# A change to a kernel

A Trainium2 kernel in raw Bass. Each change is traced through the code before it is run; then its result is given, and at the end why.

## The inputs

From the reference program:

~~~python
kernel_name = 'mk_prb_d1_jaxref_r8_7be27f'
_drawn_inputs = setup_inputs
def setup_inputs(seed: int=0):
    np.random.seed(seed)
    _w = jnp.asarray
    def _L0_attn_setup():
        import jax, jax.numpy as jnp
        import numpy as np
        N, L, D_IN, H, HD, D_OUT = (4, 256, 128, 16, 64, 128)
        DIM = H * HD
        key = jax.random.key(seed)
        ks = jax.random.split(key, 5)
        s_in = 1.0 / np.sqrt(D_IN)
        s_d = 1.0 / np.sqrt(DIM)
        return {'data': jax.random.normal(ks[0], (N, L, D_IN), jnp.float32), 'W_qkv': jax.random.uniform(ks[1], (D_IN, 3 * DIM), jnp.float32, -s_in, s_in), 'b_qkv': jax.random.uniform(ks[2], (3 * DIM,), jnp.float32, -s_in, s_in), 'W_out': jax.random.uniform(ks[3], (DIM, D_OUT), jnp.float32, -s_d, s_d), 'b_out': jax.random.uniform(ks[4], (D_OUT,), jnp.float32, -s_d, s_d)}
    _L0_attn_in = _L0_attn_setup()
    def _L0_ffn_setup():
        import jax, jax.numpy as jnp
        import numpy as np
        from jax import lax
        T, B, I, M, O = (32, 64, 128, 128, 128)
        def _xavier(key, shape):
            fan_out, fan_in = shape
            limit = float(np.sqrt(6.0 / (fan_in + fan_out)))
            return jax.random.uniform(key, shape, jnp.float32, -limit, limit)
        key = jax.random.key(seed)
        ks = jax.random.split(key, 9)
        x = jax.random.normal(ks[0], (T, B, I), jnp.float32)
        return {'x': x, 'wf': _xavier(ks[1], (M, I)), 'uf': _xavier(ks[2], (M, M)), 'bf': jnp.zeros((M,), jnp.float32), 'wi': _xavier(ks[3], (M, I)), 'ui': _xavier(ks[4], (M, M)), 'bi': jnp.zeros((M,), jnp.float32), 'wc': _xavier(ks[5], (M, I)), 'uc': _xavier(ks[6], (M, M)), 'bc': jnp.zeros((M,), jnp.float32), 'wo': _xavier(ks[7], (O, I)), 'uo': _xavier(ks[8], (O, M)), 'bo': jnp.zeros((O,), jnp.float32), 'in_c': jnp.zeros((M,), jnp.float32)}
    _L0_ffn_in = _L0_ffn_setup()
    _d = {'L0_attn_data': _L0_attn_in['data'], 'L0_attn_W_qkv': _L0_attn_in['W_qkv'], 'L0_attn_b_qkv': _L0_attn_in['b_qkv'], 'L0_attn_W_out': _L0_attn_in['W_out'], 'L0_attn_b_out': _L0_attn_in['b_out'], 'L0_ffn_wf': _L0_ffn_in['wf'], 'L0_ffn_uf': _L0_ffn_in['uf'], 'L0_ffn_bf': _L0_ffn_in['bf'], 'L0_ffn_wi': _L0_ffn_in['wi'], 'L0_ffn_ui': _L0_ffn_in['ui'], 'L0_ffn_bi': _L0_ffn_in['bi'], 'L0_ffn_wc': _L0_ffn_in['wc'], 'L0_ffn_uc': _L0_ffn_in['uc'], 'L0_ffn_bc': _L0_ffn_in['bc'], 'L0_ffn_wo': _L0_ffn_in['wo'], 'L0_ffn_uo': _L0_ffn_in['uo'], 'L0_ffn_bo': _L0_ffn_in['bo'], 'L0_ffn_in_c': _L0_ffn_in['in_c']}
    _x0 = _d['L0_attn_data']
    _d['L0_attn_data'] = jax.random.normal(jax.random.fold_in(jax.random.key(seed), 1), (8, 512, 128), dtype=_x0.dtype)
    del _x0
    return _d
def setup_inputs(seed=0):
    import zlib
    import numpy as np
    out = dict(_drawn_inputs(seed))
    spreads = {'L0_ffn_bf': (0.0, 0.736),
     'L0_ffn_bi': (0.0, 0.698),
     'L0_ffn_bc': (0.0, 0.1),
     'L0_ffn_bo': (0.0, 0.1),
     'L0_ffn_in_c': (0.0, 0.8)}
    factors = {'L0_attn_W_qkv': 3.775, 'L0_attn_b_out': 3.666}
    for name, (base, spread) in spreads.items():
        noise = np.random.default_rng([zlib.crc32(name.encode()), seed]).standard_normal(out[name].shape)
        drawn = base * np.exp(spread * noise) if base else spread * noise
        out[name] = jnp.asarray(drawn.astype(out[name].dtype))
    for name, factor in factors.items():
        out[name] = (out[name] * factor).astype(out[name].dtype)
    return out
~~~

## The kernel

This version passes the check below. Parts that the changes do not touch are left out, as marked.

~~~python
import concourse.bass as bass
from concourse import mybir
from contextlib import ExitStack
def build_block(nc, data, W_qkv, b_qkv, W_out, b_out, wf, uf, bf, wi, ui, bi, wc, uc, bc, wo, uo, bo, in_c, out):
    f32 = mybir.dt.float32
    f32r = mybir.dt.float32r
    ALU = mybir.AluOpType
    ACT = mybir.ActivationFunctionType
    AX = mybir.AxisListType
    P = 128
    N, L, D = data.shape
    DIM = W_qkv.shape[1] // 3
    PAIRS = DIM // P
    HD = P // 2
    TB = L // P
    SCALE = float(HD) ** -0.5
    EPS = 1e-5
    HALVES = 2
    BIASES = 3 * PAIRS + 6
    B_V, B_OUT, B_F, B_I, B_C, B_O, IN_C = 2 * PAIRS, 3 * PAIRS, 25, 26, 27, 28, 29
    OWN = [slice(0, HD), slice(HD, P)]
    AUX = [slice(0, 1), slice(HD, HD + 1)]
    W_PARTS = (2, 0, 1)
# ... lines 24 to 27 left out
    with ctx:
        def sb(name, shape, dt=f32):
            return ctx.enter_context(nc.sbuf_tensor(name, shape, dt))
        def sem(name):
            return ctx.enter_context(nc.semaphore(name))
# ... lines 33 to 38 left out
        XH = sb("XH", [P, N, L], f32r)
        XL = sb("XL", [P, N, L], f32r)
        WH = sb("WH", [P, 3 * DIM], f32r)
        WL = sb("WL", [P, 3 * DIM], f32r)
        WO = sb("WO", [P, PAIRS, D])
        VALL = sb("VALL", [P, TB, DIM])
        XSH = sb("XSH", [P, L], f32r)
        XSL = sb("XSL", [P, L], f32r)
        QH = sb("QH", [P, 4, L], f32r)
        QL = sb("QL", [P, 4, L], f32r)
        KH = sb("KH", [P, 4, L], f32r)
        KL = sb("KL", [P, 4, L], f32r)
        MROW = sb("MROW", [P, 2, L], f32r)
        ONEROW = sb("ONEROW", [P, P], f32r)
        PSUMK = sb("PSUMK", [P, 2, L])
        R16 = sb("R16", [P, L // 32])
        RD = sb("RD", [P, L])
        AT = sb("AT", [P, PAIRS, L])
        OT = sb("OT", [P, L])
        TI = sb("TI", [P, L])
        TG = sb("TG", [P, L])
        RES = sb("RES", [P, TB, D])
        gwH = sb("gwH", [P, 8, P], f32r)
        gwL = sb("gwL", [P, 8, P], f32r)
        DH = sb("DH", [P, L], f32r)
        DL = sb("DL", [P, L], f32r)
        NM = sb("NM", [P, 2 * TB])
        TM = sb("TM", [2 * TB, P])
        epst = sb("epst", [P, 1])
        x_all = probs[:, 1, :, :, :].rearrange("p a b l -> p (a b l)").rearrange("p (n b d) -> p n b d", n=N, d=D)
        rest = probs[:, 0, :, :, :].rearrange("p a b l -> p (a b l)")
        W_raw = rest[:, 0:3 * DIM]
        w_raw = rest[:, 3 * DIM:3 * DIM + 8 * P].rearrange("p (w i) -> p w i", w=8)
        xn = [AT[:, a, :].rearrange("p (b d) -> p b d", d=D) for a in (0, 1, 5, 6)]
        brow = AT[0:32, 2, 0:P]
        stats = AT[:, 3, 0:6 * N * TB].rearrange("p (n b c) -> p n b c", b=TB, c=6)
        mv = AT[:, 4, 0:2 * N * TB].rearrange("p (n b c) -> p n b c", b=TB, c=2)
        std = AT[:, 4, 2 * P:2 * P + N * TB].rearrange("p (n b) -> p n b", b=TB)
        rstd = AT[:, 4, 3 * P:3 * P + N * TB].rearrange("p (n b) -> p n b", b=TB)
        state, tf, ti, tg = OT[:, :], RES[:, :, :].rearrange("p b d -> p (b d)"), TI[:, :], TG[:, :]
        st = ctx.enter_context(nc.psum_tensor("st", [P, 2, 2, L], f32))
        mx = ctx.enter_context(nc.psum_tensor("mx", [P, 2, L], f32))
        pv = ctx.enter_context(nc.psum_tensor("pv", [P, L], f32))
        misc = ctx.enter_context(nc.psum_tensor("misc", [P, L], f32))
        first_v = [st[:, tb // 2, tb % 2, :] for tb in range(TB)]
        first_q, first_k = [pv[:, :], st[:, 0, 0, :], mx[:, 0, :]], [misc[:, :], st[:, 0, 1, :], mx[:, 1, :]]
        q_bank, k_bank = st[:, 0, 0, :], pv[:, :]
        GATES = (1, 2, 0)
        gate_banks = [st[:, 0, 1, :], st[:, 1, 0, :], mx[:, 1, :]]
        x_banks = [mx[:, 0, :], mx[:, 1, :]] + [st[:, 1, 0, :], st[:, 1, 1, :], pv[:, :], misc[:, :]] * 2
        w_banks = [st[:, 0, 1, :], st[:, 0, 0, :]]
        passed_sp = sem("passed_sp")
        ld_x0 = sem("ld_x0")
        ld_b, ld_x, ld_w, ld_wo = sem("ld_b"), sem("ld_x"), sem("ld_w"), sem("ld_wo")
        ld_W = [sem("ld_Wq"), sem("ld_Wk"), sem("ld_Wv")]
        id0, id1, ones_set, pads_set, eps_set = sem("id0"), sem("id1"), sem("ones_set"), sem("pads_set"), sem("eps_set")
        bias_tr, bias_col, bias_half, bias_fold, bias_fin = (sem("bias_tr"), sem("bias_col"), sem("bias_half"),
                                                             sem("bias_fold"), sem("bias_fin"))
        gw_tr, gw_hi, gw_lo = sem("gw_tr"), sem("gw_hi"), sem("gw_lo")
        bn_part, bn_done, std_done, rstd_done, xn_done, xt_done, xh_done, xl_done = (
            sem("bn_part"), sem("bn_done"), sem("std_done"), sem("rstd_done"), sem("xn_done"), sem("xt_done"),
            sem("xh_done"), sem("xl_done"))
        wh_done, wl_done = sem("wh_done"), sem("wl_done")
        state_done, state_hi, state_lo, gate_done, t_done, ab_done, h_done, ht_done = (
            sem("state_done"), sem("state_hi"), sem("state_lo"), sem("gate_done"), sem("t_done"), sem("ab_done"),
            sem("h_done"), sem("ht_done"))
        q_done, k_done, v_done, den_done, o_done, tr_done = (
            sem("q_done"), sem("k_done"), sem("v_done"), sem("den_done"), sem("o_done"), sem("tr_done"))
        st_done, mx_done, pv_done = sem("st_done"), sem("mx_done"), sem("pv_done")
        v_evac, q_hi, k_hi, exp_done, pv_evac, o_evac = (
            sem("v_evac"), sem("q_hi"), sem("k_hi"), sem("exp_done"),
            sem("pv_evac"), sem("o_evac"))
        q_lo, k_lo, red_done, max_turned, tm_done, den_used, r16_done, rd_done, out_done = (
# ... lines 112 to 115 left out
        d_xs, d_res, out_rows = sem("d_xs"), sem("d_res"), sem("out_rows")
        def wait(eng, s, value):
            if not (isinstance(value, int) and value <= 0):
                eng.wait_ge(s, value)
        def placed(n, s):
            return (4 * n + s // 2 + 1) * 32
        def batches(eng, step):
            step(0, True, False)
            with eng.Fori(1, N - 1) as n:
                step(n, False, False)
            step(N - 1, False, True)
        block = ctx.enter_context(nc.Block())
        @block.sync
        def _(sp):
# ... lines 130 to 140 left out
            def stage_x(n):
                sp.wait_ge(xl_done, 1 if isinstance(n, int) and n == 0 else N)
                sp.dma_start(XSH[:, :].bitcast(f32), XH[:, n, :].bitcast(f32)).then_inc(d_xs, 16)
                sp.dma_start(XSL[:, :].bitcast(f32), XL[:, n, :].bitcast(f32)).then_inc(d_xs, 16)
            def place_max(n, s):
                t = 8 * n + s
                sp.wait_ge(tm_done, t + 1)
                sp.sem_inc(passed_sp, 1)
                for h in range(2):
                    sp.dma_start(MROW[AUX[h], s % 2, :].bitcast(f32).rearrange("p (b j) -> p b j", j=P),
                                 TM[TB * h:TB * h + TB, :]).then_inc(d_m[s % 2], 16)
            stage_x(0)
            sp.wait_ge(pads_set, 4)
            place_max(0, 0)
            def step(n, first, last):
                for s in range(PAIRS):
                    if s == 0 and not first:
                        sp.wait_ge(state_lo, N + 1)
                        sp.dma_start(RES[:, :, :], data_t[:, n - 1, :, :]).then_inc(d_res, 16)
                    if s == 3 and not first:
                        sp.wait_ge(out_done, n)
                        sp.sem_inc(passed_sp, 1)
                        sp.dma_start(out_t[:, n - 1, :, :], RES[:, :, :]).then_inc(out_rows, 16)
                    if s == 7 and not first:
                        sp.wait_ge(out_rows, 16 * n)
                        sp.sem_inc(passed_sp, 1)
                    if not (last and s == 7):
                        place_max(n, s + 1)
                    if s == 4 and not last:
                        sp.wait_ge(v_done, 8 * n + 8)
                        sp.sem_inc(passed_sp, 1)
                        stage_x(n + 1)
# ... lines 173 to 178 left out
        def _(pool):
# ... lines 180 to 191 left out
            def lo_weights(order):
                i = W_PARTS[order]
                pool.wait_ge(wh_done, order + 1)
                nc.gpsimd.tensor_tensor(WL[:, i * DIM:(i + 1) * DIM], W_raw[:, i * DIM:(i + 1) * DIM],
                                        WH[:, i * DIM:(i + 1) * DIM], ALU.subtract).then_inc(wl_done, 1)
            for order in range(3):
                lo_weights(order)
            def normalise(t, s):
                pool.wait_ge(rd_done, t + 1)
                pool.wait_ge(pv_evac, t + 1)
                nc.gpsimd.tensor_tensor(AT[:, s % PAIRS, :], AT[:, s % PAIRS, :], RD[:, :], ALU.mult).then_inc(norm_done, 1)
            def first_sum(t, s):
                pool.wait_ge(exp_done, 4 * t + 2)
                wait(pool, den_done, t)
                e = probs[:, s % 2, :, :, :]
                nc.gpsimd.tensor_tensor(PSUMK[:, :, :], e[:, :, 0, :], e[:, :, 1, :], ALU.add).then_inc(sum_part, 1)
            def second_sum(t, s):
                pool.wait_ge(exp_done, 4 * t + 3)
                pool.wait_ge(sum_part, 2 * t + 1)
                nc.gpsimd.tensor_tensor(PSUMK[:, :, :], PSUMK[:, :, :], probs[:, s % 2, :, 2, :], ALU.add).then_inc(sum_part, 1)
            def third_sum(t, s):
                pool.wait_ge(exp_done, 4 * t + 4)
                pool.wait_ge(sum_part, 2 * t + 2)
                nc.gpsimd.tensor_tensor(PSUMK[:, :, :], PSUMK[:, :, :], probs[:, s % 2, :, 3, :], ALU.add).then_inc(sum_done, 1)
            def step(n, first, last):
                for s in range(PAIRS):
                    t = 8 * n + s
                    if not (first and s < 1):
                        first_sum(t - 1, s - 1)
                        second_sum(t - 1, s - 1)
                    if not (first and s < 2):
                        normalise(t - 2, s - 2)
                    if not (first and s < 1):
                        third_sum(t - 1, s - 1)
# ... lines 226 to 229 left out
        def _(act):
            act.wait_ge(bias_tr, 1)
            nc.scalar.copy(bcol[:, 0:BIASES], misc[:, 0:BIASES]).then_inc(bias_col, 1)
            def deviation(n0, n1):
                act.wait_ge(bn_done, TB * n1)
                act.wait_ge(eps_set, 1)
                nc.scalar.activation(std[:, n0:n1, :], mv[:, n0:n1, :, 1], ACT.Sqrt, bias=epst[:, :]).then_inc(std_done, 1)
            def hi_x(n):
                act.wait_ge(xt_done, n + 1)
                nc.scalar.copy(XH[:, n, :], x_banks[n]).then_inc(xh_done, 1)
            def hi_weights(order):
                i = W_PARTS[order]
                act.wait_ge(ld_W[i], 16)
                nc.scalar.copy(WH[:, i * DIM:(i + 1) * DIM], W_raw[:, i * DIM:(i + 1) * DIM]).then_inc(wh_done, 1)
            def tanh_gate(s, k):
                g = GATES[k]
                act.wait_ge(gate_done, 3 * s + k + 1)
                nc.scalar.activation((tf, ti, tg)[g], gate_banks[k], ACT.Tanh,
                                     bias=bcol[:, B_C:B_C + 1] if g == 2 else bhalf[:, g:g + 1],
                                     scale=1.0 if g == 2 else 0.5).then_inc(t_done, 1)
            def hi_state(step):
                act.wait_ge(state_done, step + 1)
                nc.scalar.copy(DH[:, :], state).then_inc(state_hi, 1)
            def tanh_h(n):
                act.wait_ge(h_done, n + 1)
                nc.scalar.activation(OT[:, :], mx[:, 1, :], ACT.Tanh, bias=bcol[:, B_O:B_O + 1]).then_inc(ht_done, 1)
            def hi_q(t, s, source=q_bank):
                act.wait_ge(q_done, t + 1)
                wait(act, st_done, 4 * t - 12)
                nc.scalar.activation(QH[:, s % 4, :], source, ACT.Identity,
                                     bias=bcol[:, s % PAIRS:s % PAIRS + 1]).then_inc(q_hi, 1)
            def hi_k(t, s, source=k_bank):
                act.wait_ge(k_done, t + 1)
                wait(act, st_done, 4 * t - 12)
                nc.scalar.activation(KH[:, s % 4, :], source, ACT.Identity,
                                     bias=bcol[:, PAIRS + s % PAIRS:PAIRS + s % PAIRS + 1]).then_inc(k_hi, 1)
            def evac_v(group, half, tb, source=misc):
                act.wait_ge(v_done, group + 1)
                nc.scalar.copy(VALL[:, tb, half * L:(half + 1) * L], source[:, :]).then_inc(v_evac, 1)
            def evac_pv(n, t, s):
                act.wait_ge(pv_done, t + 1)
                if s == 0:
                    wait(act, o_done, n)
                nc.scalar.copy(AT[:, s % PAIRS, :], pv[:, :]).then_inc(pv_evac, 1)
            def exps(t, s, u):
                act.wait_ge(st_done, 4 * t + u + 1)
                wait(act, pv_done, t - 1)
                if u == 3:
                    wait(act, sum_done, t - 1)
                else:
                    wait(act, sum_part, 2 * t - 2 - (1 if u < 2 else 0))
                nc.scalar.activation(probs[:, s % 2, :, u, :], st[:, u % 2, :, :], ACT.Exp,
                                     scale=SCALE).then_inc(exp_done, 1)
# ... lines 283 to 294 left out
            for n in range(2, N):
                hi_x(n)
                if n >= 6:
                    k = n - 6
                    act.wait_ge(gw_tr, k + 1)
                    nc.scalar.mul(gwH[:, 4 * k:4 * k + 4, :], w_banks[k].rearrange("p (w m) -> p w m", m=P),
                                  0.5 if k else 1.0).then_inc(gw_hi, 1)
            act.wait_ge(bias_half, 1)
            act.wait_ge(wl_done, 3)
            act.wait_ge(gw_tr, 2)
            act.wait_ge(xn_done, TB * N)
            def step(n, first, last):
                for s in range(PAIRS):
                    t = 8 * n + s
                    if not (first and s < 2):
                        evac_pv(n - int(s < 2), t - 2, (s - 2) % PAIRS)
                    exps(t, s, 0)
                    if first:
                        hi_state(s)
                    exps(t, s, 1)
                    if not (last and s >= 5):
                        hi_q(t + 3, s + 3)
                        hi_k(t + 3, s + 3)
                    if 1 <= s < 5:
                        evac_v(3 + t, 1, s - 1)
                    elif not (first and s == 0) and not (last and s >= 5):
                        evac_v(3 + t, 0, (s - 5) % PAIRS)
                    if first:
                        for k in range(3):
                            tanh_gate(s, k)
                    if s == 0 and not first:
                        tanh_h(n - 1)
                    if last and s == 7:
                        tanh_h(N - 1)
                    exps(t, s, 2)
                    exps(t, s, 3)
                if first:
                    hi_state(N)
            batches(act, step)
            evac_pv(N - 1, 8 * N - 2, 6)
            evac_pv(N - 1, 8 * N - 1, 7)
        @block.vector
        def _(dve):
            nc.vector.memset(epst[:, :], EPS).then_inc(eps_set, 1)
            def moments(m):
                for k in range(2):
                    n = 2 * m + k
                    for b in range(TB):
                        nc.vector.bn_stats(stats[:, n, b, :], x_all[:, n, b, :]).then_inc(bn_part, 1)
                for k in range(2):
                    n = 2 * m + k
                    for b in range(TB):
                        dve.wait_ge(bn_part, TB * n + b + 1)
                        nc.vector.bn_aggr(mv[:, n, b, :], stats[:, n, b, :]).then_inc(bn_done, 1)
            def inverse_deviation(count, n0, n1):
                dve.wait_ge(std_done, count)
                nc.vector.reciprocal(rstd[:, n0:n1, :], std[:, n0:n1, :]).then_inc(rstd_done, 1)
            def standardise(n):
                dve.wait_ge(rstd_done, 1 if n < 2 else 2)
                wait(dve, xt_done, n - 3)
                for b in range(TB):
                    nc.vector.tensor_scalar(xn[n % 4][:, b, :], x_all[:, n, b, :], mv[:, n, b, 0:1], rstd[:, n, b:b + 1],
                                            ALU.subtract, ALU.mult).then_inc(xn_done, 1)
            def lo_x(n):
                dve.wait_ge(xh_done, n + 1)
                nc.vector.tensor_tensor(XL[:, n, :], x_banks[n], XH[:, n, :], ALU.subtract).then_inc(xl_done, 1)
            def lo_state(step):
                dve.wait_ge(state_hi, step + 1)
                nc.vector.tensor_tensor(DL[:, :], state, DH[:, :], ALU.subtract).then_inc(state_lo, 1)
            def keep(s):
                dve.wait_ge(t_done, 3 * s + 3)
                nc.vector.scalar_tensor_tensor(tf, tf, 1.0, state, ALU.add, ALU.mult).then_inc(ab_done, 1)
            def update(s):
                dve.wait_ge(t_done, 3 * s + 3)
                nc.vector.scalar_tensor_tensor(ti, ti, 1.0, tg, ALU.add, ALU.mult).then_inc(ab_done, 1)
                dve.wait_ge(ab_done, 2 * s + 2)
                nc.vector.scalar_tensor_tensor(state, tf, 0.5, ti, ALU.mult, ALU.add).then_inc(state_done, 1)
            def lo_k(t, s, source=k_bank):
                dve.wait_ge(k_hi, t + 1)
                nc.vector.scalar_tensor_tensor(KL[:, s % 4, :], source,
                                               bcol[:, PAIRS + s % PAIRS:PAIRS + s % PAIRS + 1],
                                               KH[:, s % 4, :], ALU.add, ALU.subtract).then_inc(k_lo, 1)
            def lo_q(t, s, source=q_bank):
                dve.wait_ge(q_hi, t + 1)
                nc.vector.scalar_tensor_tensor(QL[:, s % 4, :], source, bcol[:, s % PAIRS:s % PAIRS + 1],
                                               QH[:, s % 4, :], ALU.add, ALU.subtract).then_inc(q_lo, 1)
            def maxima(t, j):
                if j == 0:
                    wait(dve, max_turned, t)
                dve.wait_ge(mx_done, 4 * t + j + 1)
                nc.vector.tensor_reduce(NM[:, :].rearrange("p (h b) -> p h b", h=2)[:, :, j], mx[:, :, :], AX.X, ALU.max,
                                        negate=True).then_inc(red_done, 1)
            def take_max(n, t, s):
                dve.wait_ge(max_turned, t + 1)
                wait(dve, d_m[(s - 1) % 2], placed(n, s - 1))
                nc.vector.tensor_copy(TM[:, :], mx[0:2 * TB, 0, 0:P]).then_inc(tm_done, 1)
            def divisors(t, source=misc):
                dve.wait_ge(den_done, t + 1)
                wait(dve, norm_done, t)
                nc.vector.transpose(RD[:, :], source[:, :]).then_inc(den_used, 1)
                dve.wait_ge(den_used, t + 1)
                nc.vector.reciprocal(R16[:, :], RD[:, :].rearrange("p (c j) -> p c j", j=32)[:, :, 0]).then_inc(r16_done, 1)
                dve.wait_ge(r16_done, t + 1)
                nc.vector.transpose(RD[:, :].rearrange("p (c j) -> p c j", j=32),
                                    R16[:, :].unsqueeze(2).to_broadcast([P, L // 32, 32])).then_inc(rd_done, 1)
            def join(n, last=False):
                dve.wait_ge(o_done, n + 1)
                dve.wait_ge(ht_done, n + 1)
                nc.vector.scalar_tensor_tensor(OT[:, :], (mx[:, 0, :] if last else mx[:, 1, :]), bfin[:, :], OT[:, :], ALU.add,
                                               ALU.add).then_inc(o_evac, 1)
            def finish(n):
                dve.wait_ge(tr_done, n + 1)
                dve.wait_ge(d_res, 16 * n + 16)
                nc.vector.tensor_tensor(RES[:, :, :], mx[:, 1, :].rearrange("p (b d) -> p b d", d=D), RES[:, :, :],
                                        ALU.add).then_inc(out_done, 1)
            def lo_gates(k):
                dve.wait_ge(gw_hi, k + 1)
                nc.vector.scalar_tensor_tensor(gwL[:, 4 * k:4 * k + 4, :],
                                               w_banks[k].rearrange("p (w m) -> p w m", m=P), 0.5 if k else 1.0,
                                               gwH[:, 4 * k:4 * k + 4, :], ALU.mult, ALU.subtract).then_inc(gw_lo, 1)
            dve.wait_ge(ld_x0, 16)
            moments(0)
            inverse_deviation(1, 0, 2)
# ... lines 418 to 420 left out
            lo_x(1)
            dve.wait_ge(bias_col, 1)
            nc.vector.tensor_scalar(bhalf[:, :], bcol[:, B_F:B_F + 2], 0.5, None, ALU.mult).then_inc(bias_half, 1)
            nc.vector.tensor_scalar(state, bcol[:, IN_C:IN_C + 1].to_broadcast([P, L]), 2.0, None,
                                    ALU.mult).then_inc(state_done, 1)
            dve.wait_ge(ld_x, 16 * (N // 2 - 1))
            for m in range(1, N // 2):
                moments(m)
# ... lines 429 to 434 left out
            for n in range(2, N):
# ... lines 436 to 440 left out
                if n == 2:
                    dve.wait_ge(bias_fold, 1)
                    nc.vector.tensor_tensor(bfin[:, :], st[:, 0, 0, 0:1], bcol[:, B_OUT:B_OUT + 1],
                                            ALU.add).then_inc(bias_fin, 1)
                if n == 5:
                    lo_gates(0)
                if n == 6:
                    take_max(0, 0, 0)
                    maxima(1, 0)
            maxima(1, 1)
            lo_gates(1)
            def step(n, first, last):
                for s in range(PAIRS):
                    t = 8 * n + s
                    if not (last and s == 7):
                        maxima(t + 1, 2)
                    if first:
                        lo_state(s)
                    if not (last and s == 7):
                        maxima(t + 1, 3)
                        take_max(n, t + 1, s + 1)
                    if not (last and s >= 5):
                        lo_q(t + 3, s + 3)
                    if s == 1 and not first:
                        join(n - 1)
                    if s == 2 and not first:
                        finish(n - 1)
                    if not (last and s >= 6):
                        maxima(t + 2, 0)
                    if not (last and s >= 5):
                        lo_k(t + 3, s + 3)
                    if not (last and s >= 6):
                        maxima(t + 2, 1)
                    if not (first and s < 1):
                        divisors(t - 1)
                    if first:
                        keep(s)
                        update(s)
                if first:
                    lo_state(N)
            batches(dve, step)
            divisors(8 * N - 1, st[:, 0, 0, :])
            join(N - 1, True)
            finish(N - 1)
        @block.tensor
        def _(pe):
            def product(dst, terms):
                for i, (stationary, moving) in enumerate(terms):
                    last = nc.tensor.matmul(dst, stationary, moving, start=(i == 0), stop=(i == len(terms) - 1))
                return last
            pe.wait_ge(id1, 1)
            pe.wait_ge(ld_b, 16 * 7)
            nc.tensor.transpose(misc[:, 0:BIASES], brow[0:BIASES, :], ident[0:BIASES, 0:BIASES]).then_inc(bias_tr, 1)
            def turn_x(n):
                pe.wait_ge(xn_done, TB * n + TB)
                if n == 2:
                    pe.wait_ge(v_evac, TB)
                if n == 4:
                    pe.wait_ge(q_lo, 1)
                if n == 5:
                    pe.wait_ge(k_lo, 1)
                if n >= 6:
                    pe.wait_ge(xl_done, n - 3)
                for b in range(TB):
                    last = nc.tensor.transpose(x_banks[n][:, b * P:(b + 1) * P], xn[n % 4][:, b, :], ident[:, :])
                last.then_inc(xt_done, 1)
            def recurrence(g, n, done, at, dst=misc):
                pe.wait_ge(state_hi, at + 1)
                pe.wait_ge(state_lo, at + 1)
                product(dst[:, :], [(gwH[:, g, :], XH[:, n, :]), (gwL[:, g, :], XH[:, n, :]),
                                     (gwH[:, g, :], XL[:, n, :]), (gwH[:, 4 + g, :], DH[:, :]),
                                     (gwL[:, 4 + g, :], DH[:, :]), (gwH[:, 4 + g, :], DL[:, :])]).then_inc(done, 1)
            def project(n, s, column, done, dst):
                nn = n + s // PAIRS
                c = slice(column + (s % PAIRS) * P, column + (s % PAIRS) * P + P)
                product(dst[:, :], [(WH[:, c], XH[:, nn, :]), (WL[:, c], XH[:, nn, :]),
                                     (WH[:, c], XL[:, nn, :])]).then_inc(done, 1)
            def project_v(half, tb, hi=XSH, lo=XSL, dst=misc):
                c = slice(2 * DIM + half * L, 2 * DIM + (half + 1) * L)
                b = slice(tb * P, (tb + 1) * P)
                product(dst[:, :], [(hi[:, b], WH[:, c]), (lo[:, b], WH[:, c]),
                                    (hi[:, b], WL[:, c])]).then_inc(v_done, 1)
            def score_maxima(t, s, b):
                if b == 0:
                    pe.wait_ge(q_hi, t + 1)
                    pe.wait_ge(k_hi, t + 1)
                    wait(pe, tm_done, t)
                wait(pe, red_done, 4 * t + b)
                for h in range(2):
                    last = nc.tensor.matmul(mx[:, h, :], QH[OWN[h], s % 4, b * P:(b + 1) * P], KH[OWN[h], s % 4, :],
                                            start=True, stop=True)
                last.then_inc(mx_done, 1)
            def turn_max(t):
                pe.wait_ge(red_done, 4 * t + 4)
                nc.tensor.transpose(mx[0:2 * TB, 0, 0:P], NM[:, :], ident[:, :]).then_inc(max_turned, 1)
            def scores(n, t, s, u):
                if u == 0:
                    pe.wait_ge(q_lo, t + 1)
                    pe.wait_ge(k_lo, t + 1)
                wait(pe, exp_done, 4 * t + u - 1)
                b = slice(u * P, (u + 1) * P)
                for i, (k, q) in enumerate(((KH, QH), (KH, QL), (KL, QH))):
                    for h in range(2):
                        nc.tensor.matmul(st[:, u % 2, h, :], k[OWN[h], s % 4, b], q[OWN[h], s % 4, :],
                                         start=(i == 0), stop=False)
                if u == 0:
                    pe.wait_ge(d_m[s % 2], placed(n, s))
                for h in range(2):
                    last = nc.tensor.matmul(st[:, u % 2, h, :], ONEROW[OWN[h], :], MROW[OWN[h], s % 2, :],
                                            start=False, stop=True)
                last.then_inc(st_done, 1)
            def values(n, t, s, kb):
                if kb == 0:
                    wait(pe, pv_evac, t)
                    pe.wait_ge(v_evac, 8 * n + (4 if s < 4 else 8))
                if kb % 2 == 0:
                    pe.wait_ge(exp_done, 4 * t + kb + 2)
                for h in range(2):
                    last = nc.tensor.matmul(pv[OWN[h], :], VALL[:, kb, s * P + h * HD:s * P + (h + 1) * HD],
                                            probs[:, s % 2, h, kb, :], start=(kb == 0), stop=(kb == TB - 1))
                if kb == TB - 1:
                    last.then_inc(pv_done, 1)
            def sums(t):
                pe.wait_ge(sum_done, t + 1)
                for h in range(2):
                    last = nc.tensor.matmul(misc[OWN[h], :], ones[:, :], PSUMK[:, h, :], start=True, stop=True)
                last.then_inc(den_done, 1)
            def project_out(dst, pairs=range(PAIRS)):
                for c in pairs:
                    last = nc.tensor.matmul(dst, WO[:, c, :], AT[:, c, :], start=(c == 0), stop=(c == PAIRS - 1))
                if c == PAIRS - 1:
                    last.then_inc(o_done, 1)
            def turn_out(n):
                pe.wait_ge(o_evac, n + 1)
                for b in range(TB):
                    last = nc.tensor.transpose(mx[:, 1, b * P:(b + 1) * P], OT[:, b * P:(b + 1) * P], ident[:, :])
                last.then_inc(tr_done, 1)
            def turn_gates(k):
                pe.wait_ge(ld_w, 16 * 8)
                for i in range(4):
                    last = nc.tensor.transpose(w_banks[k][:, i * P:(i + 1) * P], w_raw[:, 4 * k + i, :], ident[:, :])
                last.then_inc(gw_tr, 1)
# ... lines 583 to 589 left out
            for s in range(3):
                wait(pe, v_evac, 2 * s)
                if s == 2:
                    pe.wait_ge(xl_done, 2)
# ... lines 594 to 606 left out
            pe.wait_ge(q_lo, 3)
            pe.wait_ge(k_lo, 3)
            for m in range(4):
                score_maxima(0, 0, m)
# ... lines 611 to 624 left out
            def step(n, first, last):
                for s in range(PAIRS):
# ... lines 627 to 635 left out
                    if coming:
                        score_maxima(t + 1, s + 1, 3)
                    pe.wait_ge(exp_done, 4 * t + 1)
                    if ahead:
                        project(n, s + 3, 0, q_done, q_bank)
                        wait(pe, pv_evac, t - 1)
                        project(n, s + 3, DIM, k_done, k_bank)
                    if coming:
                        turn_max(t + 1)
                    wait(pe, den_used, t - 1)
                    if s == 5 and not last:
                        pe.wait_ge(d_xs, 32 * n + 64)
                    if 1 <= s < 5:
                        project_v(1, s - 1)
                    elif not (first and s == 0) and not (last and s >= 5):
                        project_v(0, (s - 5) % PAIRS)
                    if first:
                        for k in range(3):
                            if k == 1:
                                pe.wait_ge(exp_done, 4 * t + 2)
                            recurrence(GATES[k], s, gate_done, s, gate_banks[k])
                    if s == 0 and not first:
                        recurrence(3, n - 1, h_done, N, mx[:, 1, :])
                    if s == 1 and not first:
                        pe.wait_ge(norm_done, 8 * n)
                        pe.wait_ge(ht_done, n)
                        project_out(mx[:, 1, :])
                    if s == 2 and not first:
                        turn_out(n - 1)
                    if last and s == 7:
                        recurrence(3, N - 1, h_done, N, mx[:, 1, :])
                        pe.wait_ge(norm_done, 8 * N - 4)
                        project_out(mx[:, 0, :], range(PAIRS - 4))
                    if following and not special:
                        score_maxima(t + 2, s + 2, 0)
                    if ahead:
                        pe.wait_ge(q_lo, t + 4)
                    if first:
                        pe.wait_ge(t_done, 3 * s + 1)
                    scores(n, t, s, 2)
                    if following and special:
                        if first:
                            pe.wait_ge(t_done, 3 * s + 3)
                        elif s == 0:
                            pe.wait_ge(ht_done, n)
                        elif s == 1:
                            pe.wait_ge(o_evac, n)
                        elif s == 2:
                            pe.wait_ge(out_done, n)
                        score_maxima(t + 2, s + 2, 0)
                    scores(n, t, s, 3)
                    if following:
                        score_maxima(t + 2, s + 2, 1)
                    if not (first and s == 0):
                        if not (last and s >= 5):
                            pe.wait_ge(v_evac, 4 + t)
                        elif s > 5:
                            pe.wait_ge(den_used, t - 1)
                        sums(t - 1)
                        if ahead:
                            pe.wait_ge(k_lo, t + 4)
                        for kb in range(TB):
                            values(n - int(s < 1), t - 1, (s - 1) % PAIRS, kb)
            batches(pe, step)
            pe.wait_ge(norm_done, 8 * N - 2)
            project_out(mx[:, 0, :], (PAIRS - 4, PAIRS - 3))
            for kb in range(TB):
                values(N - 1, 8 * N - 1, 7, kb)
                for h in range(2):
                    last = nc.tensor.matmul(st[OWN[h], 0, 0, :], ones[:, :], probs[:, 7 % 2, h, kb, :], start=(kb == 0),
                                            stop=(kb == TB - 1))
            last.then_inc(den_done, 1)
            pe.wait_ge(norm_done, 8 * N - 1)
# ... lines 709 to 712 left out
_INS = ['L0_attn_data', 'L0_attn_W_qkv', 'L0_attn_b_qkv', 'L0_attn_W_out', 'L0_attn_b_out', 'L0_ffn_wf', 'L0_ffn_uf',
        'L0_ffn_bf', 'L0_ffn_wi', 'L0_ffn_ui', 'L0_ffn_bi', 'L0_ffn_wc', 'L0_ffn_uc', 'L0_ffn_bc', 'L0_ffn_wo',
        'L0_ffn_uo', 'L0_ffn_bo', 'L0_ffn_in_c']
def kernel(**inputs):
# ... lines 717 to 722 left out
    for name in _INS:
        a = _np.ascontiguousarray(inputs[name])
        arrays[f"in_{name}_dram"] = a
        args.append(nc.dram_tensor(f"in_{name}_dram", a.shape, _mybir.dt.from_np(a.dtype), kind="ExternalInput").ap())
    shape = arrays["in_L0_attn_data_dram"].shape
    args.append(nc.dram_tensor("out_dram", shape, _mybir.dt.float32, kind="ExternalOutput").ap())
# ... lines 729 to 732 left out
~~~

## The check

Each version is built for the chip and then run in the instruction-level simulator with its race detector on. The run must end, and the outputs must be finite and agree with the reference within bounds. A version can fail by a data race, a semaphore race, a deadlock, NaN or inf, wrong values, a read of memory that it has not written, or a refusal by the build. The simulator fills memory that was never written with NaN and refuses most reads of bytes that still belong to an earlier tile.

## Change 1, to the kernel above

~~~diff
--- before.py
+++ after.py
@@ -55,7 +55,6 @@
         RD = sb("RD", [P, L])
         AT = sb("AT", [P, PAIRS, L])
         OT = sb("OT", [P, L])
-        TI = sb("TI", [P, L])
         TG = sb("TG", [P, L])
         RES = sb("RES", [P, TB, D])
         gwH = sb("gwH", [P, 8, P], f32r)
@@ -75,16 +74,17 @@
         mv = AT[:, 4, 0:2 * N * TB].rearrange("p (n b c) -> p n b c", b=TB, c=2)
         std = AT[:, 4, 2 * P:2 * P + N * TB].rearrange("p (n b) -> p n b", b=TB)
         rstd = AT[:, 4, 3 * P:3 * P + N * TB].rearrange("p (n b) -> p n b", b=TB)
-        state, tf, ti, tg = OT[:, :], RES[:, :, :].rearrange("p b d -> p (b d)"), TI[:, :], TG[:, :]
+        state, tf, tg = OT[:, :], RES[:, :, :].rearrange("p b d -> p (b d)"), TG[:, :]
         st = ctx.enter_context(nc.psum_tensor("st", [P, 2, 2, L], f32))
         mx = ctx.enter_context(nc.psum_tensor("mx", [P, 2, L], f32))
         pv = ctx.enter_context(nc.psum_tensor("pv", [P, L], f32))
         misc = ctx.enter_context(nc.psum_tensor("misc", [P, L], f32))
         first_v = [st[:, tb // 2, tb % 2, :] for tb in range(TB)]
         first_q, first_k = [pv[:, :], st[:, 0, 0, :], mx[:, 0, :]], [misc[:, :], st[:, 0, 1, :], mx[:, 1, :]]
+        first_bank = mx[:, 1, :]
         q_bank, k_bank = st[:, 0, 0, :], pv[:, :]
-        GATES = (1, 2, 0)
-        gate_banks = [st[:, 0, 1, :], st[:, 1, 0, :], mx[:, 1, :]]
+        GATES = (0, 2, 1)
+        gate_banks = [st[:, 0, 1, :], st[:, 1, 0, :], misc[:, :]]
         x_banks = [mx[:, 0, :], mx[:, 1, :]] + [st[:, 1, 0, :], st[:, 1, 1, :], pv[:, :], misc[:, :]] * 2
         w_banks = [st[:, 0, 1, :], st[:, 0, 0, :]]
         passed_sp = sem("passed_sp")
@@ -99,6 +99,7 @@
             sem("bn_part"), sem("bn_done"), sem("std_done"), sem("rstd_done"), sem("xn_done"), sem("xt_done"),
             sem("xh_done"), sem("xl_done"))
         wh_done, wl_done = sem("wh_done"), sem("wl_done")
+        state_kept = sem("state_kept")
         state_done, state_hi, state_lo, gate_done, t_done, ab_done, h_done, ht_done = (
             sem("state_done"), sem("state_hi"), sem("state_lo"), sem("gate_done"), sem("t_done"), sem("ab_done"),
             sem("h_done"), sem("ht_done"))
@@ -244,12 +245,14 @@
             def tanh_gate(s, k):
                 g = GATES[k]
                 act.wait_ge(gate_done, 3 * s + k + 1)
-                nc.scalar.activation((tf, ti, tg)[g], gate_banks[k], ACT.Tanh,
+                nc.scalar.activation(tg if g == 2 else gate_banks[k], gate_banks[k], ACT.Tanh,
                                      bias=bcol[:, B_C:B_C + 1] if g == 2 else bhalf[:, g:g + 1],
                                      scale=1.0 if g == 2 else 0.5).then_inc(t_done, 1)
-            def hi_state(step):
+            def hi_state(step, source=misc[:, :]):
                 act.wait_ge(state_done, step + 1)
-                nc.scalar.copy(DH[:, :], state).then_inc(state_hi, 1)
+                nc.scalar.copy(DH[:, :], source).then_inc(state_hi, 1)
+            def keep_state():
+                nc.scalar.copy(state, misc[:, :]).then_inc(state_kept, 1)
             def tanh_h(n):
                 act.wait_ge(h_done, n + 1)
                 nc.scalar.activation(OT[:, :], mx[:, 1, :], ACT.Tanh, bias=bcol[:, B_O:B_O + 1]).then_inc(ht_done, 1)
@@ -309,16 +312,14 @@
                     if not (first and s < 2):
                         evac_pv(n - int(s < 2), t - 2, (s - 2) % PAIRS)
                     exps(t, s, 0)
-                    if first:
-                        hi_state(s)
                     exps(t, s, 1)
                     if not (last and s >= 5):
                         hi_q(t + 3, s + 3)
                         hi_k(t + 3, s + 3)
                     if 1 <= s < 5:
-                        evac_v(3 + t, 1, s - 1)
+                        evac_v(3 + t, 1, s - 1, first_bank if first else misc)
                     elif not (first and s == 0) and not (last and s >= 5):
-                        evac_v(3 + t, 0, (s - 5) % PAIRS)
+                        evac_v(3 + t, 0, (s - 5) % PAIRS, first_bank if first else misc)
                     if first:
                         for k in range(3):
                             tanh_gate(s, k)
@@ -328,8 +329,10 @@
                         tanh_h(N - 1)
                     exps(t, s, 2)
                     exps(t, s, 3)
-                if first:
-                    hi_state(N)
+                    if first:
+                        hi_state(s + 1)
+                        keep_state()
+            hi_state(0, state)
             batches(act, step)
             evac_pv(N - 1, 8 * N - 2, 6)
             evac_pv(N - 1, 8 * N - 1, 7)
@@ -358,17 +361,19 @@
             def lo_x(n):
                 dve.wait_ge(xh_done, n + 1)
                 nc.vector.tensor_tensor(XL[:, n, :], x_banks[n], XH[:, n, :], ALU.subtract).then_inc(xl_done, 1)
-            def lo_state(step):
+            def lo_state(step, source=misc[:, :]):
                 dve.wait_ge(state_hi, step + 1)
-                nc.vector.tensor_tensor(DL[:, :], state, DH[:, :], ALU.subtract).then_inc(state_lo, 1)
-            def keep(s):
+                nc.vector.tensor_tensor(DL[:, :], source, DH[:, :], ALU.subtract).then_inc(state_lo, 1)
+            def forget(s):
+                dve.wait_ge(t_done, 3 * s + 1)
+                wait(dve, state_kept, s)
+                nc.vector.scalar_tensor_tensor(tf, gate_banks[0], 1.0, state, ALU.add, ALU.mult).then_inc(ab_done, 1)
+            def admit(s):
                 dve.wait_ge(t_done, 3 * s + 3)
-                nc.vector.scalar_tensor_tensor(tf, tf, 1.0, state, ALU.add, ALU.mult).then_inc(ab_done, 1)
+                nc.vector.scalar_tensor_tensor(misc[:, :], misc[:, :], 1.0, tg, ALU.add, ALU.mult).then_inc(ab_done, 1)
             def update(s):
-                dve.wait_ge(t_done, 3 * s + 3)
-                nc.vector.scalar_tensor_tensor(ti, ti, 1.0, tg, ALU.add, ALU.mult).then_inc(ab_done, 1)
                 dve.wait_ge(ab_done, 2 * s + 2)
-                nc.vector.scalar_tensor_tensor(state, tf, 0.5, ti, ALU.mult, ALU.add).then_inc(state_done, 1)
+                nc.vector.scalar_tensor_tensor(misc[:, :], tf, 0.5, misc[:, :], ALU.mult, ALU.add).then_inc(state_done, 1)
             def lo_k(t, s, source=k_bank):
                 dve.wait_ge(k_hi, t + 1)
                 nc.vector.scalar_tensor_tensor(KL[:, s % 4, :], source,
@@ -449,35 +454,36 @@
                     maxima(1, 0)
             maxima(1, 1)
             lo_gates(1)
+            lo_state(0, state)
             def step(n, first, last):
                 for s in range(PAIRS):
                     t = 8 * n + s
                     if not (last and s == 7):
                         maxima(t + 1, 2)
-                    if first:
-                        lo_state(s)
-                    if not (last and s == 7):
                         maxima(t + 1, 3)
                         take_max(n, t + 1, s + 1)
                     if not (last and s >= 5):
                         lo_q(t + 3, s + 3)
+                    if first:
+                        lo_k(t + 3, s + 3)
+                        forget(s)
+                        admit(s)
                     if s == 1 and not first:
                         join(n - 1)
                     if s == 2 and not first:
                         finish(n - 1)
                     if not (last and s >= 6):
                         maxima(t + 2, 0)
-                    if not (last and s >= 5):
+                    if first:
+                        update(s)
+                    elif not (last and s >= 5):
                         lo_k(t + 3, s + 3)
                     if not (last and s >= 6):
                         maxima(t + 2, 1)
+                    if first:
+                        lo_state(s + 1)
                     if not (first and s < 1):
                         divisors(t - 1)
-                    if first:
-                        keep(s)
-                        update(s)
-                if first:
-                    lo_state(N)
             batches(dve, step)
             divisors(8 * N - 1, st[:, 0, 0, :])
             join(N - 1, True)
@@ -642,17 +648,20 @@
                         project(n, s + 3, DIM, k_done, k_bank)
                     if coming:
                         turn_max(t + 1)
-                    wait(pe, den_used, t - 1)
+                    if not first:
+                        pe.wait_ge(den_used, t - 1)
                     if s == 5 and not last:
                         pe.wait_ge(d_xs, 32 * n + 64)
                     if 1 <= s < 5:
-                        project_v(1, s - 1)
+                        project_v(1, s - 1, dst=first_bank if first else misc)
                     elif not (first and s == 0) and not (last and s >= 5):
-                        project_v(0, (s - 5) % PAIRS)
+                        project_v(0, (s - 5) % PAIRS, dst=first_bank if first else misc)
                     if first:
                         for k in range(3):
                             if k == 1:
                                 pe.wait_ge(exp_done, 4 * t + 2)
+                            if k == 2:
+                                wait(pe, den_used, t - 1)
                             recurrence(GATES[k], s, gate_done, s, gate_banks[k])
                     if s == 0 and not first:
                         recurrence(3, n - 1, h_done, N, mx[:, 1, :])
@@ -671,11 +680,11 @@
                     if ahead:
                         pe.wait_ge(q_lo, t + 4)
                     if first:
-                        pe.wait_ge(t_done, 3 * s + 1)
+                        pe.wait_ge(ab_done, 2 * s + 1)
                     scores(n, t, s, 2)
                     if following and special:
                         if first:
-                            pe.wait_ge(t_done, 3 * s + 3)
+                            wait(pe, v_evac, 4 + s if s else 0)
                         elif s == 0:
                             pe.wait_ge(ht_done, n)
                         elif s == 1:
@@ -683,19 +692,27 @@
                         elif s == 2:
                             pe.wait_ge(out_done, n)
                         score_maxima(t + 2, s + 2, 0)
+                    if first:
+                        pe.wait_ge(t_done, 3 * s + 2)
                     scores(n, t, s, 3)
                     if following:
                         score_maxima(t + 2, s + 2, 1)
-                    if not (first and s == 0):
+                    if not first:
                         if not (last and s >= 5):
                             pe.wait_ge(v_evac, 4 + t)
                         elif s > 5:
                             pe.wait_ge(den_used, t - 1)
                         sums(t - 1)
-                        if ahead:
-                            pe.wait_ge(k_lo, t + 4)
+                    if ahead:
+                        pe.wait_ge(k_lo, t + 4)
+                    if not (first and s == 0):
                         for kb in range(TB):
                             values(n - int(s < 1), t - 1, (s - 1) % PAIRS, kb)
+                    if first:
+                        pe.wait_ge(state_lo, s + 2)
+                        pe.wait_ge(state_kept, s + 1)
+                        if s > 0:
+                            sums(t - 1)
             batches(pe, step)
             pe.wait_ge(norm_done, 8 * N - 2)
             project_out(mx[:, 0, :], (PAIRS - 4, PAIRS - 3))
~~~

### Trace

1. Hunks in order.
- `TI` and `ti` go. `first_bank` = `mx[:, 1, :]`. `GATES` becomes (0, 2, 1), and `gate_banks[2]` becomes `misc`.
- New semaphore `state_kept`.
- ACT: `tanh_gate` runs in place in PSUM except for g=2. `hi_state` reads `misc`, and `keep_state` copies `misc` to `OT`. `evac_v` reads `first_bank` in the first batch. `hi_state` moves to the trip's end, with `hi_state(0, state)` before the batches.
- DVE: `forget`, `admit` and `update` replace `keep` and `update`. `lo_state` reads `misc`, and `lo_k` moves earlier in the first batch.
- PE: `project_v` goes to `mx[:, 1]` in the first batch. The `den_used` wait moves to gate k=2. Waits on `ab_done`, `v_evac`, `t_done`, `state_lo` and `state_kept` are added. `sums` moves to the end of first-batch trips.
- Lines 627 to 635 (start of PE step, the definitions of `special`, `coming` and others) are left out.

2. Is the arithmetic still the same cell? k=0 takes g=0: forget weights, `bhalf[:, 0]`, scale 0.5. k=1 takes g=2: `B_C`, scale 1.0, into `tg`. k=2 takes g=1 in `misc`. `forget` makes tf = (f+1)*state, `admit` makes misc = (i+1)*tg, and `update` makes 0.5*tf + misc. That equals the old formula on the doubled state.

3. Operand legality. Each new `scalar_tensor_tensor` has one PSUM tensor: `gate_banks[0]` with `OT`, `misc` with `TG`, `tf` with `misc`. The Trainium skill's PSUM page allows one tensor input from PSUM and requires 4-byte writes there. All are f32, and in-place access is element for element.

4. Bank st[0,1] (k=0). The PE writes it after `exp_done >= 4t+1`. `tanh_gate(s,0)` rewrites it (t_done 3s+1), and `forget` reads it and makes ab_done 2s+1. `scores(.., 2)` waits for `pe.wait_ge(ab_done, 2 * s + 1)`. For s=0 that is 1, for s=7 it is 15, and `admit(s-1)` supplied only up to 2s. So the value can only mean `forget(s)`. `q_bank` = st[0,0] is covered by `q_lo >= t+4`.

5. Bank st[1,0] (k=1). Written after `exp_done >= 4t+2`, read by ACT at t_done 3s+2. `scores(.., 3)` waits for exactly 3s+2. `scores(.., 2)` touches only st[0]. Closed.

6. Bank mx[:, 1] (first-batch V). Could `project_v` overwrite maxima? `turn_max(t+1)` precedes it and waits `red_done >= 4(t+1)+4`, hence `maxima(t+1, 3)` is finished. `take_max` reads only mx[:, 0]. Four groups are evacuated before the batches, and trip s adds one for s >= 1, making v_evac 4+s. `score_maxima(t+2, 0)` waits for 4+s; at s=0 no V exists and the wait is skipped. The branch depends on the unseen `special`; the old first-batch `t_done` guard in that branch guarded this same bank.

7. Bank misc, trip 0. Its preamble tenants include the first K and x[5]. PE waits `k_lo >= 3` for K. Gate writing follows `state_hi >= 1` and `state_lo >= 1`, whose producers sit after the hi_x and lo_x loops on the strict FIFO ACT and DVE queues. The Trainium skill's PSUM page calls those queues strict FIFO.

8. Bank misc, middle trip s=3. PE waits `den_used >= 2`: `sums(1)` was issued at the end of trip 2 and `divisors(1)` runs in DVE trip 2. Gate i is written, then tanh (t_done 12), `admit` (ab_done 8), `update` after ab_done 8 (state_done 5). ACT `hi_state(4)` waits 5, giving state_hi 5. `keep_state` gives state_kept 4, and DVE `lo_state(4)` waits state_hi 5, giving state_lo 5. PE waits `state_lo >= 5` and `state_kept >= 4`, then `sums(2)` overwrites. `divisors(2)` reads only after `den_done >= 3`. Writers are ordered against all readers.

9. Do two engines read misc together? `keep_state` follows `hi_state` on ACT, while `lo_state` waits only for `state_hi`. Nothing orders these two whole-bank reads. The Trainium skill's PSUM page counts reads against reads as a collision on silicon, so this is a real hazard there. As data, neither read changes a byte the other uses; `keep_state` writes `OT` and `lo_state` writes `DL`. Whether the detector reports read against read is not settled by the printed lines.

10. `OT`, `RES`, `TG`, `DH`. `forget(s)` waits `state_kept >= s`, so trip 3 sees three copies. `keep_state` in trip s follows `update(s)`, which waits ab_done 2s+2, so `forget(s)` has finished reading `OT`. At s=0 `OT` holds the initial state, written before `state_done` 1 and copied before `state_hi` 1. `TG` is rewritten only after a gate that needed `state_lo >= s+1`, issued behind the previous admit. `hi_state(s+1)` rewrites `DH` after all three recurrences, because `admit` waited t_done 3s+3.

11. Could the new order deadlock in trip t? DVE reaches `lo_k(t+3)` once ACT passes exps 0 and 1, `hi_q` and `hi_k`. PE supplies these with pv_evac t-1, made at ACT's trip start. `forget` and `admit` need gates; gate 2 needs den_used t-1 from the previous trip. `maxima(t+2, 0)` needs `score_maxima` after `scores(2)`, which needs `forget`, already ahead on DVE. `maxima(t+2, 1)` needs `scores(3)`, which needs exp_done 4t+2 and t_done 3s+2, both free. `lo_state` needs ACT past exps 2 and 3, and those need `sum_done >= t-1`, supplied by Pool for t-2.

12. Does the late `sums` close a loop? It needs sum_done t: Pool `third_sum(t-1)` behind `normalise(t-2)`, which needs rd_done t-1 (`divisors(t-2)`, DVE trip t-1) and pv_evac t-1 (start of ACT trip t). Both lie behind. `first_sum(t-1)` needs den_done t-1, from PE trip t-1. No cycle.

13. Removed or moved waits. The old `v_evac >= 4+t` before first-batch `sums` guarded V in misc, which has moved; `values` keeps its own v_evac wait. `k_lo >= t+4` is now waited for even at s=0 of the first batch, and `lo_k(3)` provides it. Values may overwrite pv only after that wait.

14. Handover to n=1. `state_hi` and `state_lo` count 0 to 8, so both reach 9. The SP load into `RES` waits `state_lo >= N + 1` = 9, after the last `update`. PE at t=8 waits den_used 7, from `divisors(6)` in DVE trip 7, before `project_v` reuses misc. `tanh_h(0)` writes `OT` behind `keep_state` on ACT.

15. Weighing. Counts, values and progress agree. The riskiest new access is the state kept in misc before `sums`, closed by `pe.wait_ge(state_lo, s + 2)` with `pe.wait_ge(state_kept, s + 1)`. The one open point is the ACT and DVE read pair of step 9: if the detector counts it as a bank conflict, the version falls by B. As only reads meet there, a pass is the likelier forecast, with limited confidence.

Verdict before the run: it passes the check (chance of passing: 64 in 100).

### Result

The version failed with a data race.

~~~text
PsumBankConflict: PSUM bank conflict (core 0): DVE READ(misc) and the earlier Activation READ(misc) both use PSUM bank 7, partitions 0-31, and nothing orders them: the earlier instruction is Activation instruction #38 and engine DVE is only synchronized with Activation instructions through #37.
Prior Instruction I-763 : ACT TensorCopy out=[dt.float32@OT_set:[[512, 128], [1, 512]]] in=[dt.float32@misc_set:[[512, 128], [1, 512]]]  update:S[state_kept]++1
Current Instruction I-1812 : DVE TensorTensor wait:S[state_hi]>=2 out=[dt.float32r@DL_set:[[512, 128], [1, 512]]] in=[dt.float32@misc_set:[[512, 128], [1, 512]], dt.float32r@DH_set:[[512, 128], [1, 512]]] op=AluOpType.subtract  update:S[state_lo]++1
~~~

## Trying a fix

Step 9 found this pair: `keep_state` is Activation READ(misc) #38, and DVE's `lo_state` read, waiting only `state_hi>=2`, is synchronized through #37, the `hi_state` copy. `lo_state(step)` needs `state_kept >= step`; waiting there leaves ACT's order unchanged and covers all eight trips.

~~~diff
--- before.py
+++ after.py
@@ -364,4 +364,5 @@
             def lo_state(step, source=misc[:, :]):
                 dve.wait_ge(state_hi, step + 1)
+                wait(dve, state_kept, step)
                 nc.vector.tensor_tensor(DL[:, :], source, DH[:, :], ALU.subtract).then_inc(state_lo, 1)
             def forget(s):
~~~

`keep_state` in trip s makes `state_kept` s + 1, the value `lo_state(s + 1)` now waits for; `lo_state(0, state)` skips the wait. ACT issues `keep_state` directly behind `hi_state` with no wait of its own, so no cycle appears. The next increment needs a later `update`, so the count is ordered. The remaining risk is a second bank conflict, or a left-out line such as the definition of `special`. Chance of passing: 83 in 100.

The patched version passed the check.

The pass confirms that ordering `lo_state` behind `keep_state` clears the reported conflict; the patched version was not run on a chip. This is a cure: the ACT and DVE reads of `misc` no longer meet. It gives up only that overlap, which the bank rule forbids, and keeps the whole change. PE's `pe.wait_ge(state_kept, s + 1)` is now implied by `pe.wait_ge(state_lo, s + 2)`, and may stay.

## Why change 1 failed

The rule that decides the case is on the Trainium skill's PSUM page: two engines in one bank and quadrant at once collide even when both only read. Before the change `hi_state` and `lo_state` read the state from `OT`, which is SBUF. The change keeps it in `misc` and adds `keep_state`, a second ACT read of that bank, behind the copy whose `state_hi` increment `lo_state` waits for.

On a chip the results could be wrong: the same page measured ScalarE reads against VectorE reads raising `PSUM_COLLISION` and mostly returning wrong data when the streams overlap. This kernel on a chip: not run.

The trace in hindsight. Step 9 found the exact pair, wrote "Nothing orders these two whole-bank reads", and even cited the collision rule. It then reasoned "As data, neither read changes a byte the other uses" and left the detector open. Step 15 turned that into a pass: "As only reads meet there". That leaned on the check looking only for changed bytes. An unordered pair certain in the code, under a rule that counts reads against reads, should have outweighed the steps that closed other accesses.

Step 15 also named `pe.wait_ge(state_lo, s + 2)` with `pe.wait_ge(state_kept, s + 1)` as closing the riskiest access. Those waits order the PE's next write after both readers; in the failing version they did nothing between the readers. Step 8's "Writers are ordered against all readers" is true but covers only that.

To carry over. When a change moves a value into PSUM or adds a reader there, list every access to the same bank and 32-partition quadrant, and require an order between each two on different engines, reads against reads included. A semaphore incremented by one read does not cover a later read on the same queue.
